# A change to a kernel

A Trainium2 kernel in Tile. Each change is traced through the code before it is run; then its result is given, and at the end why.

## The inputs

From the reference program:

~~~python
kernel_name = 'mk_conv_preact_d4_conv_nchw384_6df16d'
~~~

The reference program's inputs, by name, type and shape:

~~~text
x: float32 [8, 384, 32, 32]
L0_conv_dw_q: float32 [384, 1, 3, 3]
L0_conv_g_q: float32 [384]
L0_conv_b_q: float32 [384]
L0_conv_pw_q: float32 [384, 384]
L0_conv_dw_k: float32 [384, 1, 3, 3]
L0_conv_g_k: float32 [384]
L0_conv_b_k: float32 [384]
L0_conv_pw_k: float32 [384, 384]
L0_conv_dw_v: float32 [384, 1, 3, 3]
L0_conv_g_v: float32 [384]
L0_conv_b_v: float32 [384]
L0_conv_pw_v: float32 [384, 384]
L0_conv_w_out: float32 [384, 384]
L0_conv_g_out: float32 [384]
L0_conv_b_out: float32 [384]
L1_conv_gate_w: float32 [384, 4]
L1_conv_gate_b: float32 [4]
L1_conv_w1: float32 [4, 384, 384]
L1_conv_b1: float32 [4, 384]
L1_conv_w2: float32 [4, 384, 384]
L1_conv_b2: float32 [4, 384]
L2_conv_w: float32 [384, 1, 7, 7]
L2_conv_b: float32 [384]
L3_conv_f1_mlp_w1: float32 [2, 96, 12]
L3_conv_f1_mlp_b1: float32 [2, 12]
L3_conv_f1_mlp_w2: float32 [2, 12, 96]
L3_conv_f1_mlp_b2: float32 [2, 96]
L3_conv_f1_conv_w: float32 [2, 96, 1, 1, 1]
L3_conv_f1_conv_b: float32 [2, 96]
L3_conv_f2_mlp_w1: float32 [2, 96, 12]
L3_conv_f2_mlp_b1: float32 [2, 12]
L3_conv_f2_mlp_w2: float32 [2, 12, 96]
L3_conv_f2_mlp_b2: float32 [2, 96]
L3_conv_f2_conv_w: float32 [2, 96, 1, 3, 3]
L3_conv_f2_conv_b: float32 [2, 96]
L3_conv_f3_mlp_w1: float32 [2, 96, 12]
L3_conv_f3_mlp_b1: float32 [2, 12]
L3_conv_f3_mlp_w2: float32 [2, 12, 96]
L3_conv_f3_mlp_b2: float32 [2, 96]
L3_conv_f3_conv_w: float32 [2, 96, 1, 5, 5]
L3_conv_f3_conv_b: float32 [2, 96]
L3_conv_fusion_w1: float32 [384, 96]
L3_conv_fusion_b1: float32 [96]
L3_conv_fusion_w2: float32 [96, 1152]
L3_conv_fusion_b2: float32 [1152]
L3_conv_proj_w: float32 [384, 384]
L3_conv_proj_b: float32 [384]
~~~

## The kernel

This version passes the check below. Parts that the changes do not touch are left out, as marked.

~~~python
from contextlib import ExitStack
import numpy as np
import concourse.bass as bass
import concourse.tile as tile
from concourse import mybir
from concourse.masks import make_identity
from concourse._compat import with_exitstack
FP = mybir.dt.float32
AF = mybir.ActivationFunctionType
ALU = mybir.AluOpType
AX = mybir.AxisListType
PSUM = bass.MemoryType.PSUM
DRAM = bass.MemoryType.DRAM
P = 128
B, C, H, W = 8, 384, 32, 32
N = H * W
NC = C // P
HF = 512
EPS = 1e-5
HEADS, HD = 8, 48
NP = HEADS // 2
VH = HD // 2
GM = 4
NG = N // P // GM
SUM_MIN, SUM_MAX = 1e-20, 1e20
E, HID = 4, 384
GS = 12
CHUNKS = (1, 3, 0, 2)
ORDER_B = np.concatenate([np.arange(96) + 96 * c for c in CHUNKS])
ORDER_A = ORDER_B.reshape(NC, 4, 4, 8).swapaxes(1, 2).ravel()
PIECES = [
# ... lines 32 to 38 left out
NEAR = {co: [ci for ci in range(NC) if abs(ci - co) <= 1] for co in range(NC)}
K7, R7 = 7, 3
HP = H + 2 * R7
EDGE = (0, 1, 2, 29, 30, 31)
KS = (5, 3)
MR = 72
HB = B // 2
def taps(xp, dy, dx, rows=H, h0=0):
    return xp[:, dy + h0 : dy + h0 + rows, dx : dx + W]
def img(a):
    return a.rearrange("p (h w) -> p h w", w=W)
@with_exitstack
def conv_mixer_kernel(ctx: ExitStack, tc: tile.TileContext, a: dict, out: bass.AP):
    nc = tc.nc
    const = ctx.enter_context(tc.tile_pool(name="const", bufs=1))
    small = ctx.enter_context(tc.tile_pool(name="small", bufs=3))
    early_pool = ExitStack()
    early = early_pool.enter_context(tc.tile_pool(name="early", bufs=1))
    dram = ctx.enter_context(tc.tile_pool(name="raw", bufs=1, space=DRAM))
    ident = const.tile([P, P], FP, name="ident")
    make_identity(nc, ident)
    mhalf = const.tile([P, 24], FP, name="mhalf")
# ... lines 61 to 63 left out
    def group_matrix(order, pool, gp, gps):
        gt = gp.tile([C // GS, C], FP, name="gt")
# ... lines 66 to 74 left out
        if order == "A":
            gta = gp.tile([C // GS, C], FP, name="gta")
# ... lines 77 to 83 left out
        gmat[order] = pool.tile([P, len(blocks), P], FP, name=f"gmat{order}")
        for i, (ci, co) in enumerate(blocks):
            pg = gps.tile([P, P], FP, name="pg")
# ... lines 87 to 91 left out
    with tc.tile_pool(name="gprep", bufs=1) as gp, tc.tile_pool(
        name="gpsum", bufs=2, space=PSUM
    ) as gps:
        group_matrix("A", early, gp, gps)
        group_matrix("B", gp, gp, gps)
        gmem = dram.tile([P, len(blocks), P], FP, tag="gmem", name="gmem")
        nc.gpsimd.dma_start(out=gmem, in_=gmat["B"])
    def rsqrt(o, v):
        n = v.shape[1]
        ve = small.tile([P, 24], FP, tag="ve", name="ve")
        nc.vector.tensor_scalar_add(ve[:, :n], v, EPS)
        nc.gpsimd.tensor_tensor(out=o, in0=ve[:, :n], in1=mhalf[:, :n], op=ALU.pow)
    def bn_stats_of(bs, src):
        for h in range(2):
            nc.vector.bn_stats(bs[:, h, :], src[:, h * HF : (h + 1) * HF])
    def gn_coefs(mv, pool_ps, tag="gn", order="A"):
        shape = list(mv[0].shape)
        near = {co: [ci for ci in NEAR[co] if ci < shape[1]] for co in range(shape[1])}
        def flat(v):
            return v if len(shape) == 2 else v.rearrange("p c n -> p (c n)")
        def cols(v, c):
            return v[:, c : c + 1] if len(shape) == 2 else v[:, c, :]
        def over_group(v):
            ps = pool_ps.tile(shape, FP, tag=tag, name="gn_ps")
            for i, (ci, co) in enumerate(blocks):
                if ci >= shape[1] or co >= shape[1]:
                    continue
                nc.tensor.matmul(
                    cols(ps, co), lhsT=gmat[order][:, i, :], rhs=cols(v, ci),
                    start=ci == near[co][0], stop=ci == near[co][-1],
                )
            return ps
        def new(name):
            return small.tile(shape, FP, tag=f"gn_{name}{shape[1:]}", name=f"gn_{name}")
        pm = over_group(mv[0])
        gm, d, s, t = new("m"), new("d"), new("s"), new("t")
        nc.vector.tensor_copy(gm, pm)
        nc.vector.tensor_sub(d, mv[0], gm)
        nc.vector.tensor_mul(d, d, d)
        nc.vector.tensor_add(d, d, mv[1])
        pv = over_group(d)
        rsqrt(flat(s), flat(pv))
        nc.vector.scalar_tensor_tensor(
            out=t, in0=gm, scalar=-1.0, in1=s, op0=ALU.mult, op1=ALU.mult
        )
        return s, t
    def image_stats(x):
        mv = small.tile([P, 2, NC], FP, tag="gn_mv", name="gn_mv")
        for ct in range(NC):
            bs = small.tile([P, 2, 6], FP, tag="gn_bs", name="gn_bs")
            bn_stats_of(bs, x[:, ct, :])
            nc.vector.bn_aggr(mv[:, :, ct], bs.rearrange("p a s -> p (a s)"))
        return mv[:, 0], mv[:, 1]
    def affine(o, i, s, t, func=AF.Identity):
        nc.scalar.activation(o, i, func, bias=t, scale=s)
    def bn_coefs(stats, gb, n, s, t):
        mv = small.tile([P, 2, 9], FP, tag="bn_mv", name="bn_mv")
        for i in range(n):
            nc.vector.bn_aggr(mv[:, :, i], stats[:, i].rearrange("p a s -> p (a s)"))
        rsqrt(s, mv[:, 1, :n])
        nc.vector.tensor_mul(s, s, gb[:, :, 0])
        nc.vector.tensor_mul(t, mv[:, 0, :n], s)
        nc.vector.tensor_sub(t, gb[:, :, 1], t)
    def load(pool, name, eng=None):
        ap = a[name]
        t = pool.tile(list(ap.shape), FP, tag=name, name=name)
        (eng or nc.sync).dma_start(out=t, in_=ap)
        return t
    bn_s = const.tile([P, 9], FP, name="bn_s")
    bn_t = const.tile([P, 9], FP, name="bn_t")
    zn_s = const.tile([P, NC], FP, name="zn_s")
    zn_t = const.tile([P, NC], FP, name="zn_t")
    xst = early.tile([P, NC, 2 * B, 6], FP, name="xst")
    mvx = early.tile([P, 2, NC, B], FP, name="mvx")
    s1, t1 = (early.tile([P, NC, B], FP, name=f"{n}1") for n in "st")
    raw = [
        [dram.tile([P, NC, N], FP, tag=f"raw{v}_{b}", name=f"raw{v}_{b}") for b in range(B)]
        for v in range(3)
    ]
    with tc.tile_pool(name="cw", bufs=1) as cw, tc.tile_pool(name="cxt", bufs=2) as cxt:
        bn_gb = load(cw, "bn_gb", nc.scalar)
        stats = cw.tile([P, 9, 2 * B, 6], FP, name="stats")
        with tc.tile_pool(name="cx", bufs=4) as cx, tc.tile_pool(
            name="cgn", bufs=2, space=PSUM
        ) as cgn:
            for b in range(B):
                x = cx.tile([P, NC, N], FP, tag="x", name="x")
# ... lines 179 to 184 left out
        with tc.tile_pool(name="co", bufs=2, reuse_waits="tile") as co, tc.tile_pool(
            name="cy", bufs=3, reuse_waits="tile"
        ) as cy, tc.tile_pool(name="cps", bufs=2, space=PSUM, reuse_waits="tile") as cps:
            def prepare(ct):
                xt = cxt.tile([P, 32, B, H + 2], FP, tag="xt0", name="xt0")
                for row in (0, H + 1):
                    nc.gpsimd.memset(xt[:, :, :, row : row + 1], 0.0)
                for b in range(B):
                    xn = cy.tile([P, N], FP, tag="xn", name="xn")
                    nc.sync.dma_start(out=xn, in_=a["x"][b, :, ct, :])
                    affine(xn, xn, s0[:, ct, b : b + 1], t0[:, ct, b : b + 1])
                    nc.vector.transpose(
                        xt[:, :, b, 1 : 1 + H].rearrange("p c h -> p h c"), img(xn)
                    )
                return xt
            def convolve0(ct, v, xt):
                o = co.tile([P, B, H, 32], FP, tag="o", name="o")
                for u in range(4):
                    w = cy.tile([P, 2, 4, 3, W], FP, tag="w", name="w", bufs=4)
                    nc.scalar.dma_start(out=w, in_=a["w0"][ct, v, u])
                    ps = cps.tile([P, 4, 2, B, H], FP, tag="ps", name="ps")
# ... lines 206 to 220 left out
                for b in range(B):
                    y = cy.tile([P, N], FP, tag="y", name="y", bufs=4)
                    nc.vector.transpose(img(y), o[:, b])
                    bn_stats_of(stats[:, v * NC + ct, 2 * b : 2 * b + 2, :], y)
                    nc.sync.dma_start(out=raw[v][b][:, ct, :], in_=y)
            xts = [prepare(0), prepare(1)]
            for ct in range(NC):
                for v in range(3):
                    convolve0(ct, v, xts[ct])
                    if (ct, v) == (0, 2):
                        xts.append(prepare(2))
        bn_coefs(stats, bn_gb, 9, bn_s, bn_t)
    zraw = [dram.tile([P, NC, N], FP, tag=f"z{b}", name=f"z{b}") for b in range(B)]
    wpool = ExitStack()
    wp = wpool.enter_context(tc.tile_pool(name="wp", bufs=1))
# ... lines 236 to 239 left out
    zs = zpool.enter_context(tc.tile_pool(name="zs", bufs=1))
    zst = zs.tile([P, NC, 2 * B, 6], FP, name="zst")
    mvz = zs.tile([P, 2, NC, 2 * B], FP, name="mvz")
    mvxh = zs.tile([P, 2, NC, 2 * B], FP, name="mvxh")
    zx = zs.tile([P, NC, 2 * B], FP, name="zx")
    bn_gbo = load(zs, "bn_gbo")
    shift_needed = zs.tile([1, 1], mybir.dt.int32, name="shift_needed")
    def attention(shifted):
        with tc.tile_pool(name="aw", reuse_waits="tile", bufs=1) as aw, tc.tile_pool(
            name="ay", reuse_waits="tile", bufs=2
        ) as ay, tc.tile_pool(
            name="sc", reuse_waits="tile", bufs=3, space=PSUM
        ) as scp, tc.tile_pool(name="av", reuse_waits="tile", bufs=2, space=PSUM) as avp:
            pw_v = load(aw, "pw_v")
            w_out = load(aw, "w_out")
            if shifted:
                pw_q, pw_k = load(aw, "pw_qs"), load(aw, "pw_ks")
                ones_row = aw.tile([P, 1], FP, name="ones_row")
# ... lines 258 to 260 left out
            else:
                pw_q, pw_k = load(aw, "pw_q"), load(aw, "pw_k")
                own = aw.tile([P, 3], FP, name="own")
# ... lines 264 to 273 left out
            vT = aw.tile([P, N // P, HEADS * 64], FP, name="vT")
            nc.gpsimd.memset(vT, 1.0)
            chk = aw.tile([P, B * 2 * NP], FP, name="chk")
            if shifted:
                mx = aw.tile([P, 4, P], FP, name="mx")
                nc.gpsimd.memset(mx, 0.0)
            ys, kTs, qTs, atts, xs = {}, {}, {}, {}, {}
            def fetch(b):
                ys[b] = []
                for v in range(3):
                    y = ay.tile([P, NC, N], FP, tag=f"y{v}", name=f"y{v}", bufs=1)
                    nc.sync.dma_start(out=y, in_=raw[v][b])
                    ys[b].append(y)
            def activate(b, v):
                for ct in range(NC):
                    i = v * NC + ct
                    y = ys[b][v][:, ct, :]
                    affine(y, y, bn_s[:, i : i + 1], bn_t[:, i : i + 1], AF.Gelu)
            def two_banks():
                return scp.tile([P, 2, HF], FP, tag="sc", name="sc")
            def project(w, pair, y):
                ps = two_banks()
                for h in range(2):
                    for ct in range(NC):
                        nc.tensor.matmul(
                            ps[:, h, :], lhsT=w[:, ct, pair, :],
                            rhs=y[:, ct, h * HF : (h + 1) * HF],
                            start=ct == 0, stop=ct == NC - 1,
                        )
                return ps.rearrange("p h n -> p (h n)")
            def spread(w, y, o, own):
                for t in range(NC):
                    ps = project(w, t, y)
                    to = [[(0, None)], [(32, 1), (64, 2)], [(96, None)]][t]
                    affine(o[:, t, :], ps, own[:, 0:1] if own is not None else 1.0, 0.0)
                    moves = [(o[64:96, t, :], 32, 2)]
                    moves += [(o[p : p + 32, NP - 1, :], 64, i) for p, i in to]
                    for d, p, i in moves:
                        if own is None or i is None:
                            nc.vector.tensor_copy(d, ps[p : p + 32, :])
                        else:
# ... lines 315 to 317 left out
            def project_k(b):
                kT = kTs[b] = ay.tile([P, NP, N], FP, tag="kT", name="kT", bufs=1)
                if not shifted:
                    return spread(pw_k, ys[b][1], kT, None)
                for pair in range(NP):
                    affine(kT[:, pair, :], project(pw_k, pair, ys[b][1]), 1.0, ones_row)
            def project_q(b):
                qT = qTs[b] = ay.tile([P, NP, N], FP, tag="qT", name="qT", bufs=1)
                if not shifted:
                    return spread(pw_q, ys[b][0], qT, own)
                for pair in range(NP):
                    ps = project(pw_q, pair, ys[b][0])
                    nc.vector.tensor_scalar(qT[:, pair, :], ps, HD**-0.5, None, ALU.mult)
# ... lines 331 to 373 left out
            def scores(b, h, pair, g):
                es = []
                for m in range(g * GM, (g + 1) * GM):
# ... lines 377 to 385 left out
                    e = ay.tile([P, 2, HF], FP, tag="e", name="e", bufs=2 * GM)
# ... lines 387 to 389 left out
            def attend(b, h, pair, g, es):
                if g == 0:
                    attend.av = avp.tile([P, HF], FP, tag="av", name="av")
# ... lines 393 to 400 left out
                if g == NG - 1:
                    return lambda: norm(b, h, pair, av)
            def norm(b, h, pair, av):
                if pair == 0:
                    x = xs[b, h] = ay.tile([P, NC, HF], FP, tag="x", name="x", bufs=1)
                    nc.sync.dma_start(out=x, in_=a["x"][b, :, :, h * HF : (h + 1) * HF])
                    atts[b, h] = ay.tile([P, NC, HF], FP, tag="att", name="att")
                sm = ay.tile([P, HF], FP, tag="sm", name="sm")
                nc.vector.stream_shuffle(sm, av, [3] * 32)
                inv = ay.tile([P, HF], FP, tag="inv", name="inv")
# ... lines 411 to 413 left out
                else:
                    att3 = ay.tile([P, HF], FP, tag="att3", name="att3")
                    nc.vector.tensor_mul(att3, av, inv)
                    for t in range(NC):
                        nc.gpsimd.dma_start(out=atts[b, h][3::4, t, :], in_=att3[t::4, :])
                if not shifted:
                    i = (b * 2 + h) * NP + pair
                    nc.vector.scalar_tensor_tensor(
# ... lines 422 to 424 left out
            def project_out(b, h):
                att, x, k = atts.pop((b, h)), xs.pop((b, h)), 2 * b + h
                z = ay.tile([P, NC, HF], FP, tag="z", name="z", bufs=1 if shifted else 2)
# ... lines 428 to 452 left out
            for i, t in enumerate(todo):
# ... lines 454 to 469 left out
                last = (*t, es)
                if j == 3 and b > 0:
                    project_out(b - 1, 1)
                if j == per_b // 2 + 3:
# ... lines 474 to 477 left out
            if not shifted:
                ok = small.tile([P, 1], FP, tag="ok1", name="ok1")
                nc.vector.tensor_reduce(ok, chk, AX.X, ALU.min)
                nc.vector.tensor_scalar(ok, ok, SUM_MIN, None, ALU.is_gt)
                ones_col = small.tile([P, 1], FP, tag="ones1", name="ones1")
# ... lines 483 to 487 left out
    ORDERED = {mybir.EngineType.PE, mybir.EngineType.Activation, mybir.EngineType.DVE}
# ... lines 489 to 494 left out
    with tc.tile_pool(name="mg", bufs=2, space=PSUM) as mg:
        shape = [P, NC, B]
        mz, vz, dz, dx, cv, mr, vr = (
            zs.tile(shape, FP, tag=f"mom{i}", name=f"mom{i}") for i in range(7)
        )
        def by_half(v):
            v = v.rearrange("p c (b h) -> p c b h", h=2)
            return v[:, :, :, 0], v[:, :, :, 1]
        def by_channel(v):
            return v.unsqueeze(2).to_broadcast(shape)
# ... lines 505 to 526 left out
    r2mem = [dram.tile([P, B, N], FP, tag=f"r2_{ct}", name=f"r2_{ct}") for ct in range(NC)]
    x2mem = dram.tile([P, B, N], FP, tag="x2m", name="x2mem")
    y2mem = [dram.tile([NC, P, N], FP, tag=f"y2_{b}", name=f"y2_{b}") for b in range(B)]
    mv3 = const.tile([P, 2, NC, B], FP, name="mv3")
    EARLY = ((0, 0), (0, 1), (1, 0))
    KEPT = 2
    TODO = [(e, dc) for e in range(E) for dc in range(NC)]
    ewpool = ExitStack()
    hspool = ExitStack()
    hsp = hspool.enter_context(tc.tile_pool(name="hsp", bufs=1, side="right"))
    ew = ewpool.enter_context(tc.tile_pool(name="ew", bufs=1))
    er = ewpool.enter_context(tc.tile_pool(name="er", bufs=2, reuse_waits="tile"))
    eh = ewpool.enter_context(tc.tile_pool(name="eh", bufs=2, space=PSUM))
    ey = ewpool.enter_context(tc.tile_pool(name="ey", bufs=1, space=PSUM))
    b1 = load(ew, "b1")
    ones = ew.tile([P, P], FP, name="ones")
    nc.gpsimd.memset(ones, 1.0)
    NT = B * N // P
    def residual(b, cols, xp, xp_bufs):
        for ct in range(NC):
            v = xp.tile([P, N], FP, tag="xr", name="xr", bufs=xp_bufs)
            nc.sync.dma_start(out=cols[ct], in_=zraw[b][:, ct, :])
            nc.sync.dma_start(out=v, in_=a["x"][b, :, ct, :])
            nc.scalar.activation(v, v, AF.Identity, bias=zn_t[:, ct : ct + 1])
            nc.vector.scalar_tensor_tensor(
                out=cols[ct], in0=cols[ct], scalar=zn_s[:, ct : ct + 1], in1=v,
                op0=ALU.mult, op1=ALU.add,
            )
            yield
    def normed(r, b, h):
        xn = er.tile([P, NC, HF], FP, tag="xn", name="xn")
        for ct in range(NC):
            affine(
                xn[:, ct, :], r[:, ct, h * HF : (h + 1) * HF],
                s1[:, ct, b : b + 1], t1[:, ct, b : b + 1],
            )
        return xn
    def hidden(e, dc, xn, hs):
        ph = eh.tile([P, HF], FP, tag="h", name="ph")
        for ct in range(NC):
            nc.tensor.matmul(
                ph, lhsT=w1[:, e, ct, dc * P : (dc + 1) * P], rhs=xn[:, ct, :],
                start=ct == 0, stop=ct == NC - 1,
            )
        nc.scalar.activation(hs, ph, AF.Relu, bias=b1[:, e, dc : dc + 1])
    rs, stored = {}, {}
    with tc.tile_pool(name="gx", bufs=1, reuse_waits="tile") as gx:
        lg = gx.tile([P, NT, E], FP, name="lg")
        gs = gx.tile([P, NC, B, 32], FP, name="gs")
        gbias = gx.tile([P, B], FP, name="gbias")
        pls = {}
        def logits(b):
            if b % 2 == 0:
                pls[b // 2] = eh.tile([P, HF], FP, tag="pl", name="pl", bufs=1)
            pl = pls[b // 2]
            for ct in range(NC):
                for h in range(2):
                    g = 32 * (2 * (b % 2) + h)
                    nc.tensor.matmul(
                        pl[g : g + 32, :], lhsT=gs[:, ct, b, :],
                        rhs=rs[b][ct][:, h * HF : (h + 1) * HF], start=ct == 0, stop=ct == NC - 1,
                    )
        def evict(i):
            lt = gx.tile([P, HF], FP, tag="lt", name="lt", bufs=2)
            for b in range(2):
                q = slice(64 * b, 64 * b + 64)
                affine(lt[q, :], pls[i][q, :], 1.0, gbias[q, 2 * i + b : 2 * i + b + 1])
            return lt
        def by_token(i, lt):
            pt = eh.tile([P, 4, P], FP, tag="sm", name="pt")
            for m in range(4):
                nc.tensor.transpose(pt[:, m, :], lt[:, m * P : (m + 1) * P], ident)
            nc.vector.tensor_copy(
                lg[:, 16 * i : 16 * i + 16, :].rearrange("p (g m) e -> p g m e", m=4),
                pt.rearrange("p m (g e) -> p g m e", g=4)[:, :, :, :E],
            )
        def early_units():
            xns = {}
            for n, bh in enumerate(EARLY):
                for k, (e, dc) in enumerate(TODO):
                    if k == 0 and n == 0:
                        xns[bh] = normed(rs[bh[0]].tile, *bh)
                    if k == 8 and n + 1 < len(EARLY):
                        nb = EARLY[n + 1]
                        xns[nb] = normed(rs[nb[0]].tile, *nb)
                    hs = hsp.tile([P, HF], FP, tag=f"hs{n}_{k}", name=f"hs{n}_{k}")
                    hidden(e, dc, xns[bh], hs)
                    stored[bh, k] = hs
                    yield
        class Cols(list):
            tile = None
        def gates(b):
            cols = Cols()
            if b < KEPT:
                r = cols.tile = er.tile([P, NC, N], FP, tag="r", name="r")
                cols += [r[:, ct, :] for ct in range(NC)]
            else:
                cols += [gx.tile([P, N], FP, tag="rc", name="rc", bufs=5) for ct in range(NC)]
            rs[b] = cols
            return residual(b, cols, gx, 3)
        with tc.manual_schedule(engines=ORDERED):
# ... lines 628 to 631 left out
            pb = eh.tile([P, B], FP, tag="sm", name="pb")
# ... lines 633 to 642 left out
            for b in range(B):
                logits(b)
                ahead = gates(b + 1) if b + 1 < B else iter(())
                for k in range(4):
                    if k == 0 and b % 2:
                        lt = evict(b // 2)
                    next(ahead, None)
                    next(fill)
                    if k == 0 and b % 2:
                        by_token(b // 2, lt)
            for _ in fill:
# ... lines 654 to 656 left out
        def over_experts(v):
            return v.unsqueeze(2).to_broadcast([P, NT, E])
        def gtile(name, shape):
            return gx.tile([P, *shape], FP, tag=name, name=name)
# ... lines 661 to 693 left out
        pp = eh.tile([P, 2 * E], FP, tag="sm", name="pp")
# ... lines 695 to 708 left out
        cfmem = dram.tile([2 * B * E * 4, P], FP, tag="cf", name="cfmem")
        for g in range(2):
            pc = eh.tile([P, P], FP, tag="sm", name="pc")
# ... lines 712 to 718 left out
    ex = ewpool.enter_context(tc.tile_pool(name="ex", bufs=2, reuse_waits="tile"))
    def coefs(b, h, e):
        cb = ex.tile([P, HF], FP, tag="cb", name="cb", bufs=5)
        nc.sync.dma_start(
            out=cb,
            in_=cfrows[2 * b + h : 2 * b + h + 1, e * HF : (e + 1) * HF].to_broadcast([P, HF]),
        )
        return cb
    def experts(r, b, h):
        cb = [coefs(b, h, e) for e in range(E)]
        xn = None if (b, h) in EARLY else normed(r, b, h)
        py = [ey.tile([P, HF], FP, tag=f"y{oc}", name=f"y{oc}") for oc in range(NC)]
        out = [r[:, oc, h * HF : (h + 1) * HF] for oc in range(NC)]
        def scaled(k):
            e, dc = TODO[k]
            if xn is None:
                hs = stored.pop(((b, h), k))
            else:
                hs = ex.tile([P, HF], FP, tag="hs", name="hs", bufs=4)
                hidden(e, dc, xn, hs)
            nc.vector.tensor_mul(hs, hs, cb[e])
            if xn is None and dc < NC - 1:
                return hs
            for oc in range(NC) if xn is None else (dc,):
                nc.vector.scalar_tensor_tensor(
                    out=out[oc], in0=cb[e], scalar=b2[:, oc, e : e + 1], in1=out[oc],
# ... lines 745 to 759 left out
    def transpose_in(xt, b, xn):
        nc.vector.transpose(
            xt[:, :, b, R7 : R7 + H].rearrange("p c h -> p h c"), img(xn)
        )
        nc.gpsimd.tensor_copy(xt[:, :, b, 0:R7], xt[:, :, b, 2 * R7 : R7 : -1])
        nc.gpsimd.tensor_copy(
            xt[:, :, b, R7 + H : HP], xt[:, :, b, R7 + H - 2 : H - 2 : -1]
        )
    def new_xt(pool):
        return pool.tile([P, 32, B, HP], FP, tag="xt", name="xt")
    def pass_on(r, b):
        for ct in range(NC):
# ... lines 772 to 777 left out
        for ct in range(NC):
            xn2 = ex.tile([P, N], FP, tag="xn2", name="xn2")
# ... lines 780 to 788 left out
    xa = ctx.enter_context(
        tc.tile_pool(name="xa", bufs=1, side="right", reuse_waits="tile")
    )
    lw = lwpool.enter_context(
        tc.tile_pool(name="lw", bufs=3, side="right", reuse_waits="tile")
# ... lines 794 to 799 left out
    def next_weights():
        key = next(ahead, None)
        if key is None:
            return
        w = lw.tile([P, 4, K7, W + len(EDGE)], FP, tag="w", name="w")
        n, unit, c = key
        if n < K7:
            w = w.rearrange("p j k w -> p (j k w)")[:, : 4 * n * W].rearrange(
                "p (j k w) -> p j k w", j=4, k=n
            )
        weights[key] = w
        nc.sync.dma_start(out=w, in_=a["w7" if n == K7 else f"w3{n}"][unit, c])
        if n < K7:
            return
        rows = w.rearrange("p j k w -> p (j k) w")
        for c0, e0 in ((0, W), (W - R7, W + R7)):
            o = rows[:, :, c0 : c0 + R7]
            nc.gpsimd.tensor_tensor(out=o, in0=o, in1=rows[:, :, e0 : e0 + R7], op=ALU.add)
    xb = xbpool.enter_context(
        tc.tile_pool(name="xb", bufs=1, side="right", reuse_waits="tile")
    )
    xts += [new_xt(xa), new_xt(xb)]
    for b in range(B):
# ... lines 823 to 827 left out
        else:
            r = er.tile([P, NC, N], FP, tag="r", name="r")
            for _ in residual(b, [r[:, ct, :] for ct in range(NC)], ex, 2):
                pass
        for h in range(2):
            if (b, h) not in EARLY:
                experts(r, b, h)
        pass_on(r, b)
# ... lines 836 to 838 left out
    fw = ctx.enter_context(tc.tile_pool(name="fw", bufs=1, reuse_waits="tile"))
    to = ctx.enter_context(tc.tile_pool(name="to", bufs=1, reuse_waits="tile"))
    fepool, x1pool, typool, fapool = ExitStack(), ExitStack(), ExitStack(), ExitStack()
    pspool = ExitStack()
    fe = fepool.enter_context(tc.tile_pool(name="fe", bufs=1, reuse_waits="tile"))
    x1p = x1pool.enter_context(tc.tile_pool(name="x1", bufs=1, reuse_waits="tile"))
    ty = typool.enter_context(tc.tile_pool(name="ty", bufs=2, reuse_waits="tile"))
    tp = pspool.enter_context(tc.tile_pool(name="tp", bufs=2, space=PSUM, reuse_waits="tile"))
    class Banks:
        def __init__(self):
            self.banks, self.used = tp.tile([P, 4, HF], FP, tag="ps", name="ps"), 0
        def tile(self, shape, *_, **__):
            n = int(np.prod(shape[1:]))
            v = self.banks[: shape[0], self.used, :n]
            self.used += 1
            if len(shape) == 3:
                v = v.rearrange("p (a b) -> p a b", b=shape[2])
            if len(shape) == 4:
                v = v.rearrange("p (a b c) -> p a b c", b=shape[2], c=shape[3])
            return v
    def group(nb):
        ps = tp.tile([P, 4, HF], FP, tag="ps", name="ps")
        return ps.rearrange("p i (c b h) -> p i c b h", b=nb, h=H)
    def ftile(name, shape, parts=P):
        return fw.tile([parts, *shape], FP, tag=name, name=name)
# ... lines 864 to 868 left out
    sums = fe.tile([P, 2, B, 5], FP, name="sums")
    edges = fe.tile([P, 2, B, 5, 4], FP, name="edges")
    pair_s, pair_t = (fe.tile([P, HB], FP, name=f"pair_{k}") for k in "st")
    for3 = {}
    def load3():
        for name in "k1 k3 k5 bias3 mw1 mb1 mw2 mw2t fw1 fb1 fw2 fb2".split():
            for3[name] = load(fe, name)
        for name in ("projb", "proj", "projc"):
            for3[name] = load(fw, name)
        gmat["B"] = fe.tile([P, len(blocks), P], FP, name="gmatB")
        nc.sync.dma_start(out=gmat["B"], in_=gmem)
    b7 = load(fe, "b7")
    ya0 = [dram.tile([P, N], FP, tag=f"ya0_{b}", name=f"ya0_{b}") for b in range(B)]
    ya1 = [dram.tile([P, N], FP, tag=f"ya1_{q}", name=f"ya1_{q}") for q in range(HB)]
    hmem = [dram.tile([MR, N], FP, tag=f"h{b}", name=f"h{b}") for b in range(B)]
    fmem = dram.tile([P, 3, B + HB], FP, tag="fac", name="fmem")
    def prepare(b):
        if b == 0:
            xts.append(new_xt(xa))
        xn2 = ty.tile([P, N], FP, tag="xn2", name="xn2")
        nc.sync.dma_start(out=xn2, in_=x2mem[:, b, :])
        transpose_in(xts[2], b, xn2)
    def new_y():
        return ty.tile([P, N], FP, tag="y", name="y", bufs=4)
    def new_x1():
        return x1p.tile([P, 32, HB, H + 4], FP, tag="x1", name="x1")
    def finish(ct, b, o, y):
        r2 = ty.tile([P, N], FP, tag="r2", name="r2")
        nc.sync.dma_start(out=r2, in_=r2mem[ct][:, b, :])
        if y is None:
            y = new_y()
        nc.vector.transpose(img(y), o[:, b])
        yield
        nc.vector.scalar_tensor_tensor(
            out=y, in0=y, scalar=b7[:, ct : ct + 1], in1=r2, op0=ALU.add, op1=ALU.add
        )
        nc.sync.dma_start(out=y2mem[b][ct], in_=y)
        bs = small.tile([P, 2, 6], FP, tag="gn_bs", name="gn_bs")
        bn_stats_of(bs, y)
        nc.vector.bn_aggr(mv3[:, :, ct, b], bs.rearrange("p a s -> p (a s)"))
        if ct == 2:
            return
        e = edges[:, ct, b]
        v = img(y).rearrange("p (g r) w -> p g r w", r=2)[:, ::15]
        nc.vector.tensor_reduce(
            sums[:, ct, b, 1:].rearrange("p (g r) -> p g r", r=2), v, AX.X, ALU.add
        )
        v = img(y).rearrange("p h (g r) -> p g r h", r=2)[:, ::15]
        nc.vector.tensor_reduce(e[:, 0].rearrange("p (g r) -> p g r", r=2), v, AX.X, ALU.add)
        for g in range(2):
            nc.gpsimd.tensor_copy(
                e[:, 1 + 2 * g : 3 + 2 * g].rearrange("p r (k s) -> p r k s", s=2),
                img(y)[:, 30 * g : 30 * g + 2, :].rearrange("p r (k s) -> p r k s", s=2)[:, :, ::15],
            )
    def finish_all(ct, o):
        lead, ys = 2, [None] * B
        if ct < 2:
            x = new_x1().rearrange("p c b h -> p (c b h)")
            lead, ys[:HB] = B, [x[:, q * N : (q + 1) * N] for q in range(HB)]
        steps = [finish(ct, b, o, ys[b]) for b in range(B)]
        for b in range(B + lead):
            if b < B:
                next(steps[b])
            if b >= lead:
                next(steps[b - lead], None)
    def pad3(x):
        for row in (0, H + 2):
            nc.gpsimd.memset(x[:, :, :, row : row + 2], 0.0)
    xs3 = {}
    def prepare3(unit, q):
        if q == 0:
            x = new_xt(xb) if unit == 0 else new_x1()
            xs3[unit] = x[:, :, :, : H + 4]
            pad3(xs3[unit])
        y = ty.tile([P, N], FP, tag="xn2", name="xn2")
        if unit == 0:
            nc.sync.dma_start(out=y, in_=y2mem[q][0])
            affine(y, y, s01[:, 0, q : q + 1], t01[:, 0, q : q + 1])
        else:
            for half in range(2):
                nc.sync.dma_start(
                    out=y[64 * half : 64 * half + 64, :], in_=y2mem[HB * half + q][1, 0:64, :]
                )
            affine(y, y, pair_s[:, q : q + 1], pair_t[:, q : q + 1])
        nc.vector.transpose(
            xs3[unit][:, :, q, 2 : 2 + H].rearrange("p c h -> p h c"), img(y)
        )
    def reorder():
        for b in range(B):
            nc.sync.dma_start(
                out=ya0[b].rearrange("(i j c) n -> j i (c n)", i=4, j=4),
                in_=y2mem[b][0].rearrange("(j i c) n -> j i (c n)", i=4, j=4),
            )
            half, q = b // HB, b % HB
            nc.sync.dma_start(
                out=ya1[q].rearrange("(i j c) n -> j i (c n)", i=4, j=4)[2 * half : 2 * half + 2],
                in_=y2mem[b][1, 0:64, :].rearrange("(j i c) n -> j i (c n)", i=4, j=2),
            )
    def evict(o, ps, c):
        n = ps.shape[2]
        nc.scalar.copy(
            o.rearrange("p b h (i c) -> p i c (b h)", i=4)[:, :, c : c + n],
            ps.rearrange("p i c b h -> p i c (b h)"),
        )
    os3 = {}
    def convolve3(unit, n, o):
        nb = (B, HB)[unit]
        ncc = 2 * B // nb
        x, o = xs3[unit], o()
        os3[unit, n] = o
        for c in range(8):
            if c % ncc == 0:
                ps = group(nb)
            w = weights.pop((n, unit, c))
            for k in range(n):
                for j in range(4):
                    for i in range(4):
                        r = slice(32 * i, 32 * i + 32)
                        k0 = 2 - n // 2 + k
                        nc.tensor.matmul(
                            ps[32 * j : 32 * j + 32, i, c % ncc],
                            lhsT=w[r, j, k, :], rhs=x[r, 8 * j + c, :, k0 : k0 + H],
                            start=k == 0, stop=k == n - 1,
                        )
            next_weights()
            if c % ncc == ncc - 1:
                evict(o, ps, c - c % ncc)
            yield
    def run(steps, jobs=()):
        jobs = iter(jobs)
        for _ in steps:
            job = next(jobs, None)
            if job:
                job()
        for job in jobs:
            job()
    with tc.manual_schedule(engines=ORDERED | {mybir.EngineType.Pool}):
        for ct in range(NC):
            o = None
            for c in range(8):
                if c % 2 == 0:
                    ps = group(B)
                w = weights.pop((K7, ct, c))
                for k in range(K7):
                    for j in range(4):
                        for i in range(4):
                            r = slice(32 * i, 32 * i + 32)
                            nc.tensor.matmul(
                                ps[32 * j : 32 * j + 32, i, c % 2],
                                lhsT=w[r, j, k, :W], rhs=xts[ct][r, 8 * j + c, :, k : k + H],
                                start=k == 0, stop=k == K7 - 1,
                            )
                if ct == 1 and c >= 3 and c < 7:
                    for b in (2 * c - 6, 2 * c - 5):
                        prepare(b)
                next_weights()
                if c == 1:
                    if ct > 0:
                        finish_all(ct - 1, last_o)
                    o = to.tile([P, B, H, 32], FP, tag="o", name="o")
                if c % 2:
                    evict(o, ps, c - 1)
                if ct == 0 and c == 2:
                    load3()
                if ct == 2 and c == 5:
                    s01, t01 = gn_coefs((mv3[:, 0, :2], mv3[:, 1, :2]), Banks(), order="B")
                    for o2, v in ((pair_s, s01), (pair_t, t01)):
                        for half in range(2):
                            nc.vector.tensor_copy(
                                o2[64 * half : 64 * half + 64, :],
                                v[0:64, 1, half * HB : (half + 1) * HB],
                            )
                    for q in range(HB):
                        prepare3(1, q)
            last_o = o
        def o1():
            if 1 not in os3:
                os3[1] = new_xt(xa).rearrange("p c b h -> p (c b h)")
            i = 0 if (1, 5) not in os3 else HB * N
            return os3[1][:, i : i + HB * N].rearrange("p (b h c) -> p b h c", b=HB, c=32)
        run(convolve3(1, 5, o1), [lambda: finish_all(2, last_o)])
        slot = Banks()
        s, t = gn_coefs((mv3[:, 0], mv3[:, 1]), slot, order="B")
        nc.vector.tensor_copy(s3, s)
        nc.vector.tensor_copy(t3, t)
        pb = slot.tile([MR, B])
        for j in range(2):
            nc.tensor.matmul(
                pb, lhsT=for3["mw1"][:, j], rhs=t3[:, 1 + j], start=j == 0, stop=j == 1
            )
        hbias = ftile("hbias", [B], MR)
        nc.vector.tensor_scalar(hbias, pb, for3["mb1"], None, ALU.add)
        steps = convolve3(1, 3, o1)
        next(steps)
        for q in range(B):
            prepare3(0, q)
        fa = fapool.enter_context(tc.tile_pool(name="fa", bufs=1, reuse_waits="tile"))
        (
            k1, k3, k5, bias3, mw1, mb1, mw2, mw2t, fw1, fb1, fw2, fb2, projb, proj, projc
        ) = for3.values()
        def atile(name, shape, parts=P, tag=None):
            return fa.tile([parts, *shape], FP, tag=tag or name, name=name)
        def windows():
            global_ = atile("q", [2 * B, 5, 5])
            nc.vector.tensor_scalar(
                sums[:, :, :, 0], mv3[:, 0, :2, :], float(N), None, ALU.mult
            )
            sf = sums.rearrange("p j b r -> p (j b) r")
            ef = edges.rearrange("p j b r e -> p (j b) r e")
            win = atile("win", [2 * B, 5, 5])
            nc.vector.tensor_copy(global_[:, :, :, 2], sf)
            for d, d0, e in ((1, 2, 3), (0, 1, 2), (3, 2, 0), (4, 3, 1)):
                nc.vector.tensor_sub(global_[:, :, :, d], global_[:, :, :, d0], ef[:, :, :, e])
            nc.vector.tensor_copy(win[:, :, 2, :], global_[:, :, 0, :])
            for d, d0, e in ((1, 2, 3), (0, 1, 2), (3, 2, 0), (4, 3, 1)):
                nc.vector.tensor_sub(win[:, :, d, :], win[:, :, d0, :], global_[:, :, 1 + e, :])
            count = atile("count", [5, 5])
            for d in range(5):
                for e in range(5):
                    nc.gpsimd.memset(
                        count[:, d, e : e + 1], float((H - abs(d - 2)) * (W - abs(e - 2)))
                    )
            ksum = atile("ksum", [2, 25])
            nc.vector.tensor_copy(ksum, k5)
            def mid(k, j, n):
                o = (5 - n) // 2
                return k[:, j, :].rearrange("p (a b) -> p a b", b=5)[:, o : o + n, o : o + n]
            for j in range(2):
                nc.vector.tensor_add(
                    mid(ksum, j, 3), mid(ksum, j, 3), k3[:, j, :].rearrange("p (a b) -> p a b", b=3)
                )
                nc.vector.tensor_add(ksum[:, j, 12:13], ksum[:, j, 12:13], k1[:, j, :])
            kcount = atile("kcount", [2, 25])
            csum = atile("csum", [2])
            nc.vector.tensor_mul(
                kcount, ksum,
                count.rearrange("p a b -> p (a b)").unsqueeze(1).to_broadcast([P, 2, 25]),
            )
            nc.vector.tensor_reduce(csum, kcount, AX.X, ALU.add)
            wsum = atile("wsum", [2, B])
            for j in range(2):
                wj = win[:, j * B : (j + 1) * B].rearrange("p b d e -> p b (d e)")
                nc.vector.tensor_mul(wj, wj, ksum[:, j].unsqueeze(1).to_broadcast([P, B, 25]))
                nc.vector.tensor_reduce(wsum[:, j], wj, AX.X, ALU.add)
            bsum = atile("bsum", [NC])
            nc.vector.tensor_reduce(bsum, bias3, AX.X, ALU.add)
            mean = atile("mean", [NC, B])
            nc.vector.memset(mean[:, 2], 0.0)
            for j in range(2):
                nc.vector.tensor_scalar(mean[:, j], t3[:, j], csum[:, j : j + 1], None, ALU.mult)
                nc.vector.tensor_mul(wsum[:, j], wsum[:, j], s3[:, j])
                nc.vector.tensor_add(mean[:, j], mean[:, j], wsum[:, j])
            return mean, bsum
        def hidden3(i):
            slot = Banks()
            for b in (2 * i, 2 * i + 1):
                ys = []
                for j in range(2):
                    ys.append(new_y())
                    nc.sync.dma_start(out=ys[j], in_=y2mem[b][1 + j])
                mw1s = fa.tile([P, 2, MR], FP, tag="mw1s", name="mw1s", bufs=2)
                nc.vector.tensor_mul(
                    mw1s, mw1, s3[:, 1:3, b : b + 1].to_broadcast([P, 2, MR])
                )
                hid = ty.tile([MR, N], FP, tag="r2", name="hid")
                for h in range(2):
                    cols = slice(h * HF, (h + 1) * HF)
                    ph = slot.tile([MR, HF])
                    for j in range(2):
                        nc.tensor.matmul(
                            ph, lhsT=mw1s[:, j], rhs=ys[j][:, cols], start=j == 0, stop=j == 1
                        )
                    nc.scalar.activation(
                        hid[:, cols], ph, AF.Gelu, bias=hbias[:, b : b + 1],
                        accum_out=hsum[:, b, h : h + 1],
                    )
                nc.sync.dma_start(out=hmem[b], in_=hid)
        mean, bsum = windows()
        run(steps, [None, None, lambda: hidden3(0)])
        hidden3(1)
        g1 = atile("g1", [B], 96)
        def branch_mean():
            hs = atile("hs", [B], MR)
            nc.vector.tensor_add(hs, hsum[:, :, 0], hsum[:, :, 1])
            slot = Banks()
            pa = slot.tile([P, 2, B])
            for j in range(2):
                nc.tensor.matmul(
                    pa[:, j], lhsT=mw2[:, j * P : (j + 1) * P], rhs=hs, start=True, stop=True
                )
            nc.vector.tensor_add(mean[:, 1:3], mean[:, 1:3], pa)
            for ct in range(NC):
                nc.vector.tensor_scalar(
                    mean[:, ct], mean[:, ct], 1.0 / N, bsum[:, ct : ct + 1], ALU.mult, ALU.add
                )
            pf = slot.tile([96, B])
            for ct in range(NC):
                nc.tensor.matmul(
                    pf, lhsT=fw1[:, ct, :], rhs=mean[:, ct], start=ct == 0, stop=ct == NC - 1
                )
            nc.scalar.activation(g1, pf, AF.Gelu, bias=fb1)
        cbias = ftile("cbias", [NC, B])
        def branch_weights():
            pg = Banks().tile([P, NC, 3, B])
            for ct in range(NC):
                for i in range(3):
                    nc.tensor.matmul(
                        pg[:, ct, i], lhsT=fw2[:, ct, i, :], rhs=g1, start=True, stop=True
                    )
            wb = atile("wb", [NC, 3, B])
            red = atile("red", [NC, B])
            redb = red.unsqueeze(2).to_broadcast([P, NC, 3, B])
            nc.vector.tensor_add(wb, pg, fb2.unsqueeze(3).to_broadcast([P, NC, 3, B]))
            nc.vector.tensor_reduce(red, wb.rearrange("p c i b -> p c b i"), AX.X, ALU.max)
            nc.vector.tensor_sub(wb, wb, redb)
            nc.scalar.activation(wb, wb, AF.Exp)
            nc.vector.tensor_reduce(red, wb.rearrange("p c i b -> p c b i"), AX.X, ALU.add)
            nc.vector.reciprocal(red, red)
            nc.vector.tensor_mul(wb, wb, redb)
            fac = atile("fac", [2, 3, B], tag="win")
            con = atile("con", [2, B])
            for j in range(2):
                nc.vector.tensor_copy(fac[:, j, 1:], wb[:, j, 1:])
                for o, v in ((fac[:, j, 0], s3), (con[:, j], t3)):
                    nc.vector.scalar_tensor_tensor(
                        out=o, in0=wb[:, j, 0], scalar=k1[:, j, 0:1], in1=v[:, j],
                        op0=ALU.mult, op1=ALU.mult,
                    )
            nc.sync.dma_start(out=fmem[:, :, :B], in_=fac[:, 0])
            for half in range(2):
                nc.sync.dma_start(
                    out=fmem[64 * half : 64 * half + 64, :, B:],
                    in_=fac[0:64, 1, :, half * HB : (half + 1) * HB],
                )
            for i in range(4):
                nc.sync.dma_start(
                    out=factor[32 * i : 32 * i + 32],
                    in_=fmem.rearrange("(j i c) k n -> i j c k n", i=4, j=4)[i],
                )
            cb = atile("cb", [NC, B, 3], tag="q")
            nc.vector.tensor_mul(
                cb, wb.rearrange("p c i b -> p c b i"),
                bias3.unsqueeze(2).to_broadcast([P, NC, B, 3]),
            )
            nc.vector.tensor_reduce(cbias, cb, AX.X, ALU.add)
            nc.vector.tensor_add(cbias[:, 0:2], cbias[:, 0:2], con)
            for j in range(2):
                nc.vector.tensor_mul(
                    w2[:, j].rearrange("p b (i r) -> p b i r", i=3),
                    mw2t[:, j].rearrange("p (i r) -> p i r", i=3).unsqueeze(1).to_broadcast(
                        [P, B, 3, MR // 3]
                    ),
                    wb[:, 1 + j].rearrange("p i b -> p b i").unsqueeze(3).to_broadcast(
                        [P, B, 3, MR // 3]
                    ),
                )
        def output_bias():
            po = Banks().tile([P, NC, B])
            for oc in range(NC):
                for ct in range(NC):
                    nc.tensor.matmul(
                        po[:, oc], lhsT=proj[:, ct, oc * P : (oc + 1) * P], rhs=cbias[:, ct],
                        start=ct == 0, stop=ct == NC - 1,
                    )
            nc.vector.tensor_add(obias, po, projb.unsqueeze(2).to_broadcast([P, NC, B]))
        run(
            convolve3(0, 5, lambda: to.tile([P, B, H, 32], FP, tag="o", name="o")),
            [
                None, lambda: hidden3(2), None, lambda: hidden3(3), reorder, branch_mean, None,
                branch_weights,
            ],
        )
        fapool.close()
        typool.close()
        x1pool.close()
        fepool.close()
        o3p = ctx.enter_context(tc.tile_pool(name="o3", bufs=1, reuse_waits="tile"))
        run(
            convolve3(0, 3, lambda: o3p.tile([P, B, H, 32], FP, tag="o", name="o")),
            [None, None, None, output_bias],
        )
    pspool.close()
    xbpool.close()
    lwpool.close()
    with tc.tile_pool(name="py", reuse_waits="tile", bufs=3) as py, tc.tile_pool(
        name="pp3", reuse_waits="tile", bufs=3, space=PSUM
    ) as pp:
        pairs = {}
        def combined(unit, q, tag):
            k = B * unit + q
            v = py.tile([P, N], FP, tag=tag, name=tag, bufs=(2, HB)[unit])
            c3 = py.tile([P, N], FP, tag="c3", name="c3", bufs=2)
            ya = py.tile([P, N], FP, tag="ya", name="ya", bufs=2)
            nc.sync.dma_start(out=ya, in_=ya1[q] if unit else ya0[q])
            nc.vector.transpose(img(v), os3[unit, 5][:, q])
            nc.vector.transpose(img(c3), os3[unit, 3][:, q])
            nc.scalar.activation(v, v, AF.Identity, scale=factor[:, 2, k : k + 1])
            for i, o in ((1, c3), (0, ya)):
                nc.vector.scalar_tensor_tensor(
                    out=v, in0=o, scalar=factor[:, i, k : k + 1], in1=v,
                    op0=ALU.mult, op1=ALU.add,
                )
            return v
        def project3(b):
            half, q = b // HB, b % HB
            hid = py.tile([MR, N], FP, tag="hid", name="hid", bufs=2)
            nc.sync.dma_start(out=hid, in_=hmem[b])
            res = py.tile([P, NC, N], FP, tag="res", name="res", bufs=2)
            nc.sync.dma_start(out=res, in_=y2mem[b].rearrange("c p n -> p c n"))
            c0 = combined(0, b, "c0")
            if half == 0:
                pairs[q] = combined(1, q, "c1")
            pm = pp.tile([MR, C], FP, tag="pj", name="pm")
            for j in range(2):
                nc.tensor.matmul(pm, lhsT=w2[:, j, b], rhs=proj[:, 1 + j], start=j == 0, stop=j == 1)
            wm = py.tile([MR, C], FP, tag="wm", name="wm")
            nc.scalar.copy(wm, pm)
            for oc in range(NC):
                oc_cols = slice(oc * P, (oc + 1) * P)
                for h in range(2):
                    cols = slice(h * HF, (h + 1) * HF)
                    po = pp.tile([P, HF], FP, tag="pj", name="po")
                    nc.tensor.matmul(po, lhsT=wm[:, oc_cols], rhs=hid[:, cols], start=True, stop=False)
                    nc.tensor.matmul(
                        po, lhsT=projc[:, 1 + half, oc_cols], rhs=pairs[q][:, cols],
                        start=False, stop=False,
                    )
                    nc.tensor.matmul(
                        po, lhsT=projc[:, 0, oc_cols], rhs=c0[:, cols], start=False, stop=True
# ... lines 1298 to 1310 left out
    def tiles(v, order=ORDER_A):
        v = v[order].reshape(NC, P, *v.shape[1:])
        return np.moveaxis(v, 0, 1)
    def tiles_b(v):
        return tiles(v, ORDER_B)
    def rows(v, n):
        return np.moveaxis(v.reshape(n, P, *v.shape[1:]), 0, 1)
# ... lines 1318 to 1361 left out
    def banded(v):
        v = v.reshape(NC, 4, 4, 8, *v.shape[1:])
        return v.transpose(0, 3, 1, 5, 2, 4, 6).reshape(NC, 8, P, 4, K7, -1)
# ... lines 1365 to 1408 left out
def kernel(**inputs):
# ... lines 1410 to 1413 left out
    for name, v in lay_out(inputs).items():
        arrays[f"in_{name}"] = v
        aps[name] = nc.dram_tensor(
            f"in_{name}", v.shape, mybir.dt.from_np(v.dtype), kind="ExternalInput"
        ).ap()
    out = nc.dram_tensor("out_0", (B, C, N), FP, kind="ExternalOutput").ap()
# ... lines 1420 to 1424 left out
~~~

## The check

Each version is built for the chip and then run in the instruction-level simulator with its race detector on. The run must end, and the outputs must be finite and agree with the reference within bounds. A version can fail by a data race, a semaphore race, a deadlock, NaN or inf, wrong values, a read of memory that it has not written, or a refusal by the build. The simulator fills memory that was never written with NaN and refuses most reads of bytes that still belong to an earlier tile. Tile gives a tile its slot at its first write; tiles of one tag take their slots in the order in which the code first writes them, while other ready work may be reordered; a deadlock over slots is found when the kernel is built. The race detector takes semaphore waits and drains, with what follows from them, as order. Queue order serves between TensorE's matmuls and transposes, except in the row-tile case below; on another engine it does not order a compute instruction's write after an earlier compute instruction's read, whatever the distance. It also counts as data races, when nothing orders them, two engines on one PSUM bank and 32-partition quadrant, reads included; two matmuls from different row tiles of one tiling mode into one bank and quadrant; and two Pool instructions in which different Q7 cores both read or both write the same 16 partitions, the cores being counted from each operand's start partition. A wait on an engine's compute instruction covers its earlier compute instructions. Most reads of SBUF or PSUM bytes last written under another tensor's name are refused, padding included.

## Change 1, to the kernel above

~~~diff
--- before.py
+++ after.py
@@ -929,6 +929,8 @@
         for b in range(B + lead):
             if b < B:
                 next(steps[b])
+            if b >= lead - 1:
+                yield
             if b >= lead:
                 next(steps[b - lead], None)
     def pad3(x):
@@ -1018,19 +1020,22 @@
                                 lhsT=w[r, j, k, :W], rhs=xts[ct][r, 8 * j + c, :, k : k + H],
                                 start=k == 0, stop=k == K7 - 1,
                             )
-                if ct == 1 and c >= 3 and c < 7:
-                    for b in (2 * c - 6, 2 * c - 5):
-                        prepare(b)
                 next_weights()
-                if c == 1:
+                if c == 0:
                     if ct > 0:
-                        finish_all(ct - 1, last_o)
+                        rest = finish_all(ct - 1, last_o)
+                        next(rest)
                     o = to.tile([P, B, H, 32], FP, tag="o", name="o")
                 if c % 2:
                     evict(o, ps, c - 1)
+                for _ in range(((0,) * 8, (0, 1, 1, 1, 1, 1, 2, 2), (1, 2, 2, 2, 2, 0, 0, 0))[ct][c]):
+                    next(rest, None)
+                if ct == 1 and c >= 1 and c < 5:
+                    for b in (2 * c - 2, 2 * c - 1):
+                        prepare(b)
                 if ct == 0 and c == 2:
                     load3()
-                if ct == 2 and c == 5:
+                if ct == 2 and c == 4:
                     s01, t01 = gn_coefs((mv3[:, 0, :2], mv3[:, 1, :2]), Banks(), order="B")
                     for o2, v in ((pair_s, s01), (pair_t, t01)):
                         for half in range(2):
@@ -1046,7 +1051,13 @@
                 os3[1] = new_xt(xa).rearrange("p c b h -> p (c b h)")
             i = 0 if (1, 5) not in os3 else HB * N
             return os3[1][:, i : i + HB * N].rearrange("p (b h c) -> p b h c", b=HB, c=32)
-        run(convolve3(1, 5, o1), [lambda: finish_all(2, last_o)])
+        rest = finish_all(2, last_o)
+        def finish_one(q=None):
+            next(rest, None)
+            if q is not None:
+                prepare3(0, q)
+        jobs = [finish_one] * 6 + [lambda q=q: finish_one(q) for q in range(3)]
+        run(convolve3(1, 5, o1), jobs)
         slot = Banks()
         s, t = gn_coefs((mv3[:, 0], mv3[:, 1]), slot, order="B")
         nc.vector.tensor_copy(s3, s)
@@ -1058,9 +1069,7 @@
             )
         hbias = ftile("hbias", [B], MR)
         nc.vector.tensor_scalar(hbias, pb, for3["mb1"], None, ALU.add)
-        steps = convolve3(1, 3, o1)
-        next(steps)
-        for q in range(B):
+        for q in range(3, B):
             prepare3(0, q)
         fa = fapool.enter_context(tc.tile_pool(name="fa", bufs=1, reuse_waits="tile"))
         (
@@ -1143,9 +1152,8 @@
                         accum_out=hsum[:, b, h : h + 1],
                     )
                 nc.sync.dma_start(out=hmem[b], in_=hid)
+        run(convolve3(1, 3, o1), [None] * 5 + [lambda: hidden3(0)])
         mean, bsum = windows()
-        run(steps, [None, None, lambda: hidden3(0)])
-        hidden3(1)
         g1 = atile("g1", [B], 96)
         def branch_mean():
             hs = atile("hs", [B], MR)
@@ -1234,8 +1242,8 @@
         run(
             convolve3(0, 5, lambda: to.tile([P, B, H, 32], FP, tag="o", name="o")),
             [
-                None, lambda: hidden3(2), None, lambda: hidden3(3), reorder, branch_mean, None,
-                branch_weights,
+                lambda: hidden3(1), None, lambda: hidden3(2), None, lambda: hidden3(3),
+                reorder, branch_mean, branch_weights,
             ],
         )
         fapool.close()
~~~

### Trace

**Step 1. The hunks in order.**
- `finish_all` gains `if b >= lead - 1: yield`, so it becomes a generator over the `finish` steps. It touches `r2`, `y`, `x1`, `mv3`, `y2mem`, `sums` and `edges`.
- In the `ct` loop, the start of `finish_all` moves from c == 1 to c == 0, and the rest is advanced by a table of counts. `prepare` moves to c = 1..4 and the order-B `gn_coefs` to c == 4 (PSUM tag `ps`).
- `run(convolve3(1, 5, o1), ...)` now gets nine jobs. Each advances `rest`, and the last three also call `prepare3(0, q)`.
- `next(steps)` goes, and `prepare3(0, q)` after `hbias` covers q = 3..7.
- `hidden3(0)` runs at c = 5 of `convolve3(1, 3)`, and `windows()` follows it.
- `hidden3(1..3)`, `reorder` and `branch_mean` are re-placed in `convolve3(0, 5)`.

**Step 2. How many advances does `finish_all` need for ct 0 and 1?**
There `lead` is 8 and b runs 0..15. Yields occur at b = 7..15, nine in all, so ten advances exhaust it.
- Advance 1 runs all eight first halves and stops at b = 7.
- Advance 2 does no `finish` work and stops at b = 8.
- Advance 3 runs the second half of step 0; advance 6 that of step 3; advance 10 that of step 7.

`next(rest)` at c == 0 is one. The ct = 1 row `(0, 1, 1, 1, 1, 1, 2, 2)` adds 9, and the ct = 2 row `(1, 2, 2, 2, 2, 0, 0, 0)` adds 9. Both reach ten. At ct = 0 the row is zeros, so the unbound `rest` is never touched.

**Step 3. Is `o` reused too early?**
`to` has one slot. Advance 1 traces every `nc.vector.transpose(img(y), o[:, b])` before the new `o` is created, and its first write is `evict(o, ps, c - 1)` at c = 1. All readers precede it; Tile's slot release orders the two. Closed.

**Step 4. Do `r2`, `y` and `x1` block?**
`r2` has two slots while eight first halves load it. The third load waits for step 0's `scalar_tensor_tensor`, now behind `prepare(0)`'s transpose on the Vector queue, which needs an `xn2` load on the sync queue. Could those close a cycle? The schedule fixes `ORDERED | {mybir.EngineType.Pool}`, and `ORDERED` holds PE, Activation and DVE. Sync is not held to program order and `xn2` is another tag, so that ready load can go ahead of the blocked `r2` load.
`y` takes four tiles per `finish_all` for ct < 2, against `bufs=4`; the earlier four end in the ct = 1 second halves, before c = 0 of ct = 2. `x1` is next written by `pad3` at ct = 2, c = 4, after the row's ninth advance. No cycle appears.

**Step 5. `prepare` at c = 1..4.**
b = 2c-2 and 2c-1 give 0,1 / 2,3 / 4,5 / 6,7. At b = 0 `new_xt(xa)` replaces `xts[0]`, whose last matmul is at ct = 0, c = 7. All eight images are present before ct = 2 reads `xts[2]`. Closed.

**Step 6. `gn_coefs` at ct = 2, c == 4.**
Does `Banks()` land on the live group? Tag `ps` has two slots of four banks. The c = 4 group holds one until `evict` at c = 5, and `Banks()` takes the one freed by the c = 3 evict. The c = 6 group follows on the slot that `Banks()` used. The banks differ, so a `start` flag there cannot clear the open group's bits. The inputs `mv3[:, 0, :2]` and `mv3[:, 1, :2]` are complete by step 2.

**Step 7. How many advances does `finish_all(2, last_o)` get?**
`last_o` belongs to ct = 2, so `lead` is 2. b runs 0..9 and yields occur at b = 1..9, again nine, so ten advances are needed. By hand:
- Advance 1: first halves of 0 and 1; stop at b = 1.
- Advance 2: first half of 2; stop at b = 2.
- Advance 3: second half of 0, first half of 3; stop at b = 3.
- Advance 6: second half of 3, first half of 6; stop at b = 6.
- Advance 8: second half of 5; stop at b = 8.
- Advance 9: second half of 6; stop at b = 9.
- Advance 10: second half of 7, then the end.

The callers are `jobs = [finish_one] * 6 + [lambda q=q: finish_one(q) for q in range(3)]`, nine jobs with one `next(rest, None)` each. `convolve3(1, 5, o1)` yields eight times, so `run` calls eight jobs, and its trailing `for job in jobs` calls the ninth. There is no extra `next(rest)` like the one at c == 0, and no later printed line advances `rest`. Advance 10 never happens.

**Step 8. What is lost?**
The second half of `finish(2, 7, ...)` contains the bias and residual add, `nc.sync.dma_start(out=y2mem[b][ct], in_=y)` and `nc.vector.bn_aggr(mv3[:, :, ct, b], ...)`. So `y2mem[7][2]` and `mv3[:, :, 2, 7]` get no write. `mv3` is a single `const` tile and the other `bn_aggr` calls fill other columns; no printed line sets it beforehand.
The first reader comes right after the run: `gn_coefs((mv3[:, 0], mv3[:, 1]), slot, order="B")`. In `over_group`, the matmuls with ci = 2 take `rhs=cols(v, 2)`, which is `mv3[:, 0, 2, :]`, column 7 included. Those bytes were never written and hold the simulator's NaN fill. The result goes through `gm`, `d`, `s` and `t` to `s3` and `t3`. Later, `hidden3(3)` loads `y2mem[7][2]` through `y2mem[b][1 + j]` with b = 7, j = 1, and `project3(7)` loads all of `y2mem[7]`. These are unwritten reads too.

**Step 9. `prepare3(0, q)` and the moved `hidden3`.**
q = 0 creates `new_xt(xb)`; `xts[1]` was last read at ct = 1. q = 0..2 come from the jobs and q = 3..7 afterwards, all before `convolve3(0, 5)`. `s01` and `t01` have the shape `[2, 8]` in their tag, so the full-width `gn_coefs` does not displace them.
`hidden3(0)` runs after `s3`, `hbias` and `mw1` exist, and its `Banks()` takes the slot beside the c = 4..7 group. `hidden3(1)` to `hidden3(3)` run at c = 0, 2 and 4, and `branch_mean` at c = 6, after all `hsum` writers. `windows()` sets `mean` before `branch_mean` uses it. These close.

**Step 10. Forecast.**
The waits and slots appear sound, and no race or cycle was found. The missing tenth advance is certain on every schedule. Its first effect is the matmul read of `mv3[:, 0, 2, 7]`, never written; NaN in later values would be its consequence. The forecast is a failure by a read of unwritten memory, with NaN on the way as the nearest alternative label.

Verdict before the run: it reads memory that it has not written, or goes out of bounds (chance of passing: 3 in 100).

### Result

The version read memory that it had not written, or went out of bounds.

~~~text
RuntimeError: Attempt to read data for sbuf tensor mv3_18054 (id: 1709) accessed memory that's partially uninitialized
~~~

## Trying a fix

Steps 7 and 8 found this: `mv3_18054` is the `mv3` tile whose column `[:, :, 2, 7]` lacks its `bn_aggr`, because nine jobs serve ten advances. A repair can supply one more; a `next(rest)` at creation matches the start at `c == 0`.

~~~diff
--- before.py
+++ after.py
@@ -1053,4 +1053,5 @@
             return os3[1][:, i : i + HB * N].rearrange("p (b h c) -> p b h c", b=HB, c=32)
         rest = finish_all(2, last_o)
+        next(rest)
         def finish_one(q=None):
             next(rest, None)
~~~

One advance at creation and nine from `jobs` make ten, so the second half of `finish(2, 7, ...)` is traced in the ninth job, before `gn_coefs` reads `mv3` and `hidden3(3)` reads `y2mem[7][2]`. The other advances come one job earlier; at most three `y` tiles overlap against `bufs=4`. The remaining risk is a slot cycle in the new order, or a race in the moved `prepare3` and `hidden3` that the first fault hid; the walk through the tags showed none. Chance of passing: 86 in 100.

The patched version passed the check.

The run confirms that the tenth advance removes the unwritten read, and that the moved `prepare3` and `hidden3` calls pass the check; the patched version was not run on a chip. The patch cures the fault. It gives up a little of the placement: the first halves of images 0 and 1 are traced before `convolve3(1, 5, o1)` starts, not in its first job. By the code, a `next(rest, None)` after that `run` and before `gn_coefs` would also supply the tenth advance; it was not run.

## Why change 1 failed

The rule comes from the check: most reads of bytes that were never written are refused, as the read of `mv3` was here. The code adds that work after a generator's last yield is traced only if one more advance follows.

In the first kernel `finish_all` was a plain function that ran its loop to the end, so each second half was traced before the coefficients were computed.

By the code a chip would be harmed too: image 7 would take its coefficients and `y2mem[7][2]` from leftover bytes. Not run.

The trace in hindsight. The forecast was right. Step 7 decided it, and its count holds, as does step 8's path from the missing work to the first reader. Step 2's count for ct 0 and 1 also holds.

Step 4's cycle argument leans on the scheduler moving a ready sync load ahead, which the check's account of Tile allows but the printed code does not show happening. The result settles that the build found no slot deadlock, since the simulator ran. The failing run stopped before most of the accesses of step 9. The patched version ran them and passed, which bears out that step's conclusion for the order with the tenth advance in place. The unwritten `y2mem[7][2]` of step 8 shares the cause, and the patched version does not have it.

To carry over. When a function is turned into a generator advanced by hand, count its yields and the work after the last one, then compare with the advances at each call site; work after the nth yield needs advance n + 1, and `next(rest, None)` does not report that it is missing.
